# A change to a kernel

A Trainium2 kernel in raw Bass. Each change is traced through the code before it is run; then its result is given, and at the end why.

## The inputs

The reference program's inputs, by name, type and shape:

~~~text
x: float32 [8, 256, 256]
ctx_1024: float32 [8, 77, 256]
L0_attn_W_qkv: float32 [256, 768]
L0_attn_W_proj: float32 [256, 256]
L0_attn_b_proj: float32 [256]
L0_xattn_wq: float32 [256, 256]
L0_xattn_bq: float32 [256]
L0_xattn_wk: float32 [256, 256]
L0_xattn_bk: float32 [256]
L0_xattn_wv: float32 [256, 256]
L0_xattn_bv: float32 [256]
L0_xattn_wo: float32 [256, 256]
L0_xattn_bo: float32 [256]
L0_ffn_Wg: float32 [8, 256]
L0_ffn_W1: float32 [8, 682, 256]
L0_ffn_W2: float32 [8, 682, 256]
L0_ffn_W3: float32 [8, 256, 682]
L1_attn_ln_gamma: float32 [256]
L1_attn_ln_beta: float32 [256]
L1_attn_Wq: float32 [256, 1024]
L1_attn_Wk: float32 [256, 1024]
L1_attn_Wv: float32 [256, 1024]
L1_attn_Wo: float32 [1024, 256]
L1_xattn_Wv: float32 [16, 16]
L1_xattn_Wk: float32 [16, 16]
L1_xattn_Wq: float32 [16, 16]
L1_xattn_Wo: float32 [256, 256]
L1_xattn_bo: float32 [256]
L1_ffn_Wr: float32 [8, 256]
L1_ffn_W1: float32 [8, 1024, 256]
L1_ffn_b1: float32 [8, 1024]
L1_ffn_W2: float32 [8, 256, 1024]
L1_ffn_b2: float32 [8, 256]
~~~

## The kernel

This version passes the check below. Parts that the changes do not touch are left out, as marked.

~~~python
from contextlib import ExitStack
import concourse.bass as bass
from concourse import mybir
P = 128
ALU = mybir.AluOpType
ACT = mybir.ActivationFunctionType
AX = mybir.AxisListType
F32 = mybir.dt.float32
BF16 = mybir.dt.bfloat16
I32 = mybir.dt.int32
U32 = mybir.dt.uint32
B, S, D = 8, 256, 256
SC = 77
HEADS = 16
QT_N = S // P
DT = D // P
TILES = B * QT_N
# ... lines 18 to 20 left out
NB = 4
HALF_WINDOW = 64
MASKED = -1.0e30
EXPERTS = 8
TOP = 2
REGION = TILES
SPARES = QT_N * TOP + 1
TABLE_BLOCKS = EXPERTS * REGION + SPARES
TOKENS = B * S
TOKEN, GATE, FIRST_EXPERT, ROW = D, D + 1, D + 3, D + 4
def count(per_batch, b, j):
    return (b + 1) * per_batch + j + 1
def attention(nc, name, env, dh, windowed=False, cross=False, affine=None, q_scale=1.0,
# ... lines 34 to 36 left out
    X, ident, identb, neg_half, eps = env["X"], env["ident"], env["identb"], env["neg_half"], env["eps"]
    wmask = env.get("wmask")
# ... lines 39 to 41 left out
    G = 2 if cross else 1
# ... lines 43 to 46 left out
    first_key = (0, HALF_WINDOW) if windowed else (0, 0)
# ... lines 48 to 52 left out
    NT = NG // GP
    NF_OUT = NT + 1
    NV = 1 if cross else S // P
# ... lines 56 to 73 left out
    plan = {}
    start = 2
    if cross:
        plan = {1: [("f", ("ct", 0))], 2: [("f", ("xt", 0))], 3: [("f", qev[0]), ("k", kev[0])], 4: [("k", kev[1])],
                6: [("k", kev[2])]}
    else:
        plan[start] = [("f", ("xt", 0))]
# ... lines 81 to 87 left out
    with ExitStack() as stack:
        def sb(n, shape, dt=F32):
            return stack.enter_context(nc.sbuf_tensor(f"{name}_{n}", shape, dt))
        used = []
        def sem(n):
            used.append(nc.alloc_semaphore(f"{name}_{n}"))
            return used[-1]
        ps_s = stack.enter_context(nc.psum_tensor(f"{name}_ps_s", [P, 2, 512], F32))
        ps_t = stack.enter_context(nc.psum_tensor(f"{name}_ps_t", [P, 2, 512], F32))
        ps_o = stack.enter_context(nc.psum_tensor(f"{name}_ps_o", [P, 512], F32))
        RING = 1 if route else 2
        ps_f = stack.enter_context(nc.psum_tensor(f"{name}_ps_f", [P, RING, 512], F32))
        ps_r = stack.enter_context(nc.psum_tensor(f"{name}_ps_r", [P, 512], F32)) if route else None
        ps_k = stack.enter_context(nc.psum_tensor(f"{name}_ps_k", [P, 512], F32))
        stats = sb("stats", [P, QT_N, 6])
        mv = sb("mv", [P, QT_N, 2])
        veps = sb("veps", [P, QT_N])
        rstd = sb("rstd", [P, QT_N])
        carrier = sb("carrier", [P, 1])
        xn = sb("xn", [P, QT_N, D])
        xt = sb("xt", [P, DT, S])
# ... lines 109 to 111 left out
        k_m = [sb(f"k_m{i}", [P, HEADS, keys]) for i in range(2)]
        v_w = dv if dh == 16 else dh
        v_s = [sb(f"v_s{i}", [P, NV, HEADS, v_w]) for i in range(2)]
        pitch = S + HALF_WINDOW if windowed else width
        prob = sb("prob", [P, NB, QT_N * G, pitch])
# ... lines 117 to 121 left out
        o_t = sb("o_t", [P, NT, S])
        stats_done, var_done, rstd_done, xn_done = sem("stats"), sem("var"), sem("rstd"), sem("xn")
# ... lines 124 to 126 left out
        scores_done, max_done = sem("scores"), sem("max")
        exp_done, rtot_done, norm_done = sem("exp"), sem("rtot"), sem("norm")
        turned, turned_free = sem("turned"), [sem("turned_free0"), sem("turned_free1")]
# ... lines 130 to 133 left out
        bias_done, veps_done, carried = sem("bias"), sem("veps"), sem("carried")
# ... lines 135 to 139 left out
            index, index_f = sb("index", [P, QT_N, 8], U32), sb("index_f", [P, QT_N, TOP])
# ... lines 141 to 179 left out
        with nc.Block() as block:
# ... lines 181 to 530 left out
            def _(eng):
# ... lines 532 to 596 left out
                def tail(b, par):
                    if route:
# ... lines 599 to 603 left out
                        eng.wait_ge(scattered[1], (B // 2 + 1) * 64)
                run(step, front, tail, eng)
            @block.tensor
            def _(eng):
                for s, n in ((front_done, NF), (keys_done, NK), (scores_done, NU), (turned, NU), (out_done, NO)):
                    eng.sem_inc(s, n)
                if route:
                    eng.sem_inc(r_filled, 3)
# ... lines 612 to 627 left out
                def front_event(nb, par, ev):
# ... lines 629 to 632 left out
                    if ev[0] == "xt":
                        eng.wait_ge(xn_done, count(QT_N, nb, QT_N - 1))
# ... lines 635 to 643 left out
                    elif ev[0] == "q":
                        eng.wait_ge(front_free, count(NF, nb, f_at[("xt", 0)]))
                        for cc in range(per_bank):
                            ins = project(bank[:, cc * S:(cc + 1) * S], wq, (ev[1] * per_bank + cc) * P, P, xt)
                    else:
                        eng.wait_ge(front_free, count(NF, nb, f_at[("xt", 0)]))
# ... lines 650 to 658 left out
                def key_event(nb, par, ev):
# ... lines 660 to 663 left out
                    else:
                        eng.wait_ge(front_free, count(NF, nb, f_at[("xt", 0)]))
# ... lines 666 to 675 left out
                def scores(nb, par, j):
                    eng.wait_ge(exp_done, count(NU, nb, j - 2))
                    c = j * G // hpc
                    last_k = c if cross else c // per_bank
                    eng.wait_ge(keys_free, count(NK, nb, last_k))
                    eng.wait_ge(front_free, count(NF, nb, f_at[("q", c // per_bank)]))
                    for q in range(QT_N):
                        n = G * width
                        out = ps_s[:, j % 2, q * n:(q + 1) * n]
                        k0 = first_key[q]
                        h = head_of(j * G)
                        rhs = k_m[par][:, h:h + 3:2, :] if cross else k_m[par][:, h, k0:k0 + width]
                        ins = eng.matmul(out, q_t[par][:, c, q * P:(q + 1) * P], rhs, start=True, stop=not windowed)
                        if windowed:
                            ins = eng.matmul(out, identb[:, :], wmask[:, q, :], start=False, stop=True)
                    ins.then_inc(scores_done, 1)
                def turn(b, par, j):
# ... lines 693 to 705 left out
                    ins.then_inc(turned, 1)
                def values(b, par, g):
# ... lines 708 to 744 left out
                def step_values(kind, b, par, i):
                    if kind != "first" and i % UG == 0 and i >= UG:
                        values(b, par, i // UG - 1)
                    if kind in ("mid", "last") and i == 0:
                        values(b - 1, 1 - par, NG - 1)
                def route_step(b, par, i):
                    if not route or i not in (3, 4, 6):
                        return
                    e = (3, 4, 6).index(i)
                    eng.wait_ge(r_emptied, count(3, b, e - 1))
                    if e == 0:
                        eng.wait_ge(r_xn_done, count(1, b, 0))
                        for c in range(DT):
                            for q in range(QT_N):
                                ins = eng.transpose(ps_r[:, c * S + q * P:c * S + (q + 1) * P],
                                                    xr[:, par, q, c * P:(c + 1) * P], ident[:, :])
                    elif e == 1:
# ... lines 762 to 764 left out
                                                 route["wr"][:, t, :], start=(t == 0), stop=(t == DT - 1))
                    else:
                        eng.wait_ge(both_done, count(1, b, 0))
                        w = QT_N * EXPERTS
                        for a, m in enumerate((route["before"], route["ones"])):
                            ins = eng.matmul(ps_r[:, a * w:(a + 1) * w], m[:, :], both[:, :, :].rearrange("p q e -> p (q e)"),
                                             start=True, stop=True)
                    ins.then_inc(r_filled, 1)
                def tail(b, par):
                    values(b, par, NG - 1)
                    projection(b)
                    for i in range(NU):
                        route_step(b, par, i)
                def projection(b):
                    eng.wait_ge(out_free, count(NF_OUT, b, NT - 1))
                    for q in range(QT_N):
                        for g in range(NT):
                            ins = eng.matmul(ps_o[:, q * D:(q + 1) * D], o_t[:, g, q * P:(q + 1) * P], wo[:, g, :],
# ... lines 783 to 788 stand in the diff
    X, ident, neg_half, eps = env["X"], env["ident"], env["neg_half"], env["eps"]
    gamma, beta = affine
    DH = 64
    QUAD = 4
    STEPS = HEADS // QUAD
    RING = 2 * QUAD
    KT = S // P
    FIRST = ["x", "q0", "k0"]
    REST = ["k1", "q1", "v0", "v1", "v2", "v3", "q2"]
    PLAN = [[[(0, "k2")], [(-1, "o0")], [(-1, "o1")], []],
            [[(1, "x"), (0, "q3")], [(0, "k3")], [(1, "q0")], []],
            [[(1, "k0")], [(1, "k1")], [(1, "q1")], [(1, "v0")]],
            [[(1, "v1")], [(1, "v2")], [(1, "v3")], [(1, "q2")]]]
    steps = [(b, s) for b in range(B) for s in range(STEPS)]
    def plan(b, s, k):
        return [(b + n, e) for n, e in PLAN[s][k] if 0 <= b + n < B]
    events = [(0, e) for e in FIRST + REST] + [e for b, s in steps for k in range(QUAD) for e in plan(b, s, k) if e[1][0] != "o"]
    at = {ev: g for g, ev in enumerate(events)}
    on_scalar = [e[0] in "xq" for _, e in events]
    with ExitStack() as stack:
        def sb(n, shape, dt=F32):
            return stack.enter_context(nc.sbuf_tensor(f"{name}_{n}", shape, dt))
        used = []
        def sem(n):
            used.append(nc.alloc_semaphore(f"{name}_{n}"))
            return used[-1]
        ps_s = stack.enter_context(nc.psum_tensor(f"{name}_ps_s", [P, QUAD, 512], F32))
        ps_t = stack.enter_context(nc.psum_tensor(f"{name}_ps_t", [P, 512], F32))
        ps_o = stack.enter_context(nc.psum_tensor(f"{name}_ps_o", [P, 512], F32))
        ps_f = stack.enter_context(nc.psum_tensor(f"{name}_ps_f", [P, 2, 512], F32))
        stats, mv = sb("stats", [P, QT_N, 6]), sb("mv", [P, QT_N, 2])
        veps, rstd = sb("veps", [P, QT_N]), sb("rstd", [P, QT_N])
        xn, xt = sb("xn", [P, QT_N, D]), [sb(f"xt{i}", [P, DT, S]) for i in range(2)]
        q_t = [sb(f"q_t{i}", [P, HEADS // 2, S]) for i in range(2)]
        k_t = [sb(f"k_t{i}", [P, HEADS // 2, S]) for i in range(2)]
        v_s = [sb(f"v_s{i}", [P, KT, HEADS, DH]) for i in range(2)]
        prob = sb("prob", [P, RING, QT_N, S])
        nmax, total, rtot = (sb(n, [P, RING, QT_N]) for n in ("nmax", "total", "rtot"))
        prob_t = [sb(f"prob_t{i}", [P, QUAD, 512]) for i in range(2)]
        o_t = [sb(f"o_t{i}", [P, HEADS // 2, S]) for i in range(2)]
        stats_done, var_done, veps_done, rstd_done, xn_done = (sem(n) for n in ("stats", "var", "veps", "rstd", "xn"))
        made = sem("made")
        taken_scalar, taken_vector = sem("taken_scalar"), sem("taken_vector")
        scores_done, max_done, exp_done = sem("scores"), sem("max"), sem("exp")
        rtot_done, norm_done, turned = sem("rtot"), sem("norm"), sem("turned")
        even_out, odd_out = sem("even_out"), sem("odd_out")
        values_done, o_out = sem("values"), sem("o_out")
        projected, added = sem("projected"), sem("added")
# ... lines 837 to 847 left out
        with nc.Block() as block:
            @block.vector
            def _(eng):
                def norm(b, part):
                    tiles = range(b * QT_N, (b + 1) * QT_N)
                    if part == 0:
                        eng.wait_ge(x_back[b], 16)
                        for q, t in enumerate(tiles):
                            eng.bn_stats(stats[:, q, :], X[:, t, :]).then_inc(stats_done, 1)
                        eng.wait_ge(stats_done, (b + 1) * QT_N)
                        for q in range(QT_N):
                            ins = eng.bn_aggr(mv[:, q, :], stats[:, q, :])
                        ins.then_inc(var_done, 1)
                    else:
                        eng.wait_ge(rstd_done, b + 1)
                        if b:
                            eng.wait_ge(made, at[b - 1, "x"] + 1)
                        for q, t in enumerate(tiles):
                            ins = eng.tensor_scalar(xn[:, q, :], X[:, t, :], mv[:, q, 0:1], rstd[:, q:q + 1], ALU.subtract, ALU.mult)
                        ins.then_inc(xn_done, 1)
                def take(b, e):
                    if e[0] not in "kv":
                        return
                    g, n = at[b, e], int(e[1])
                    eng.wait_ge(made, g + 1)
                    if e[0] == "k":
                        dst = k_t[b % 2][:, 2 * n:2 * n + 2, :]
                        src = ps_f[:, g % 2, :].rearrange("p (c s) -> p c s", c=2)
                    else:
                        dst = v_s[b % 2][:, n // 2, n % 2 * 8:n % 2 * 8 + 8, :]
                        src = ps_f[:, g % 2, :].rearrange("p (h d) -> p h d", d=DH)
                    eng.tensor_copy(dst, src).then_inc(taken_vector, 1)
                def maximum(b, s, k):
                    j = head(b, s, k)
                    eng.wait_ge(scores_done, j + 1)
                    src = ps_s[:, k, :].rearrange("p (q s) -> p q s", q=QT_N)
                    eng.tensor_reduce(nmax[:, j % RING, :], src, AX.X, ALU.max, negate=True).then_inc(max_done, 1)
                def totals(b, s, pair):
                    j = head(b, s, 2 * pair)
                    eng.wait_ge(exp_done, j + 2)
                    eng.reciprocal(rtot[:, j % RING:j % RING + 2, :], total[:, j % RING:j % RING + 2, :]).then_inc(rtot_done, 1)
                def turned_out(b, s, k):
                    eng.wait_ge(turned, head(b, s, k) + 1)
                    eng.tensor_copy(prob_t[s % 2][:, k, :], ps_t[:, :]).then_inc(even_out, 1)
                def add_projection(b):
                    eng.wait_ge(projected, b + 1)
                    xb = X[:, b * QT_N:(b + 1) * QT_N, :]
                    eng.tensor_tensor(xb, xb, ps_o[:, :].rearrange("p (q d) -> p q d", q=QT_N), ALU.add).then_inc(added, 1)
# ... lines 896 to 929 left out
            def _(eng):
                def take(b, e):
                    if e[0] not in "xq":
                        return
                    g = at[b, e]
                    eng.wait_ge(made, g + 1)
                    src = ps_f[:, g % 2, :].rearrange("p (c s) -> p c s", c=2)
                    if e == "x":
                        for c in range(DT):
                            ins = eng.activation(xt[b % 2][:, c, :], src[:, c, :], ACT.Identity, bias=beta[:, c:c + 1], scale=gamma[:, c:c + 1])
                    else:
                        n = int(e[1])
                        ins = eng.activation(q_t[b % 2][:, 2 * n:2 * n + 2, :], src, ACT.Copy, scale=q_scale)
                    ins.then_inc(taken_scalar, 1)
                def exponentials(b, s, k):
                    j = head(b, s, k)
                    eng.wait_ge(max_done, j + 1)
# ... lines 947 to 949 left out
                    ins.then_inc(exp_done, 1)
                def out(b, s):
                    eng.wait_ge(values_done, nth(b, s))
                    eng.activation(o_t[b % 2][:, 2 * s:2 * s + 2, :], ps_o[:, :].rearrange("p (c s) -> p c s", c=2), ACT.Copy).then_inc(o_out, 1)
                def turned_out(b, s, k):
                    eng.wait_ge(turned, head(b, s, k) + 1)
                    eng.activation(prob_t[s % 2][:, k, :], ps_t[:, :], ACT.Copy).then_inc(odd_out, 1)
# ... lines 957 to 987 left out
                def spread(b):
                    eng.wait_ge(var_done, b + 1)
                    eng.tensor_tensor(veps[:, :], mv[:, :, 1], eps[:, 0:QT_N], ALU.add).then_inc(veps_done, 1)
                    eng.wait_ge(veps_done, b + 1)
                    eng.tensor_tensor(rstd[:, :], veps[:, :], neg_half[:, 0:QT_N], ALU.pow).then_inc(rstd_done, 1)
# ... lines 993 to 1039 left out
                def scores(b, s):
                    taken(eng, (b, f"q{s}"))
                    taken(eng, (b, f"k{s}"))
                    for pair in range(2):
                        j = head(b, s, 2 * pair)
                        if j >= QUAD:
                            eng.wait_ge(exp_done, j - QUAD + 2)
                        for q in range(QT_N):
                            for k in range(2):
                                rows = slice(k * DH, (k + 1) * DH)
                                ins = eng.matmul(ps_s[:, 2 * pair + k, q * S:(q + 1) * S], q_t[b % 2][rows, 2 * s + pair, q * P:(q + 1) * P],
                                                 k_t[b % 2][rows, 2 * s + pair, :], start=True, stop=True)
                                if q == QT_N - 1:
                                    ins.then_inc(scores_done, 1)
# ... lines 1054 to 1063 left out
                def values(b, s):
                    n = nth(b, s)
                    eng.wait_ge(even_out, 2 * n)
                    eng.wait_ge(odd_out, 2 * n)
                    if s == 0:
                        taken(eng, (b, "v3"))
                        if b:
                            eng.wait_ge(added, b)
                    if n > 1:
                        eng.wait_ge(o_out, n - 1)
                    for pair in range(2):
                        for c in range(KT):
                            for k in range(2):
                                ins = eng.matmul(ps_o[k * DH:(k + 1) * DH, pair * S:(pair + 1) * S], v_s[b % 2][:, c, 4 * s + 2 * pair + k, :],
                                                 prob_t[s % 2][:, 2 * pair + k, c * S:(c + 1) * S], start=(c == 0), stop=(c == KT - 1))
                    ins.then_inc(values_done, 1)
# ... lines 1080 to 1108 left out
LISTED = MAX_BLOCKS + 2
def expert_weights(nc, stack, name, columns, tiles, wa, wd, b1=None, b2=None):
    def sb(n, shape):
        return stack.enter_context(nc.sbuf_tensor(f"{name}_{n}", shape, F32))
# ... lines 1113 to 1129 left out
    def tb(n, shape, dt=F32):
# ... lines 1131 to 1153 left out
        linked(eng.tensor_tensor_scan(cum_f[:, 1:EXPERTS + 1], env["ones"][:, 0:EXPERTS], blocks_f[:, :], 0.0,
                                      ALU.mult, ALU.add))
        eng.tensor_copy(base_i[:, :], cum_f[:, :])
        linked(eng.tensor_scalar(blocks_f[:, :], blocks_f[:, :], -1.0, float(REGION), ALU.mult, ALU.add))
        shape = [P, LISTED, EXPERTS - 1]
# ... lines 1159 to 1172 left out
def moe(nc, name, env, gated, weights, listed, route=None, afterwards=None):
    ident = env["ident"]
    CHUNKS = 3 if gated else 4
    n_w = weights["loads"]
    used = list(listed["sems"])
    def sem(n):
        used.append(nc.alloc_semaphore(f"{name}_{n}"))
        return used[-1]
# ... lines 1181 to 1186 left out
    with ExitStack() as inner:
        def tb(n, shape, dt=F32):
            return inner.enter_context(nc.sbuf_tensor(f"{name}_{n}", shape, dt))
# ... lines 1190 to 1193 left out
        ps_y = inner.enter_context(nc.psum_tensor(f"{name}_ps_y", [P, 512], F32))
# ... lines 1195 to 1197 left out
        rows = tb("rows", [P, ROW])
# ... lines 1199 to 1202 left out
        turn, carried = tb("turn", [P, 1]), sem("carried")
# ... lines 1204 to 1211 left out
        cleared, through = sem("cleared"), sem("through")
        def experts_loop(eng, body, after=None):
# ... lines 1214 to 1229 left out
        with nc.Block() as block:
# ... lines 1231 to 1254 left out
            def _(eng):
                eng.dma_start(table[(TABLE_BLOCKS - 1) * P:TABLE_BLOCKS * P, :], route["zero"][:, 0, :]).then_inc(y_stored, 16)
                eng.wait_ge(route["kept"], 16 * B)
                eng.memset(turn[:, :], 0.0).then_inc(carried, 1)
                def carry(n):
                    eng.wait_ge(carried, n + 1)
                    eng.tensor_tensor(turn[:, :], env["eps"][:, 0:1], env["eps"][:, 0:1], ALU.add).then_inc(carried, 1)
                def body(n, par, pair, place, e):
                    eng.wait_ge(y_done, count(1, n, 0))
                    carry(n)
                    eng.indirect_dma_start(route["sums"], bass.IndirectOffsetOnAxis(ap=token[:, 0:1], axis=0), y[:, :], None,
                                           bounds_check=TOKENS - 1, oob_is_err=False, compute_op=ALU.add).then_inc(y_stored, 16)
                experts_loop(eng, body)
                last = eng.value_load(base_i[0:1, EXPERTS:EXPERTS + 1], min_val=EXPERTS, max_val=MAX_BLOCKS)
                eng.wait_ge(y_stored, (last + 1) * 16)
                carry(last)
# ... lines 1271 to 1342 left out
            def _(eng):
                if gated:
                    eng.sem_inc(hid_done, CHUNKS)
                    eng.memset(hid[:, CHUNKS - 1, P:2 * P], 0.0).then_inc(cleared, 1)
                    eng.wait_ge(cleared, 1)
                eng.sem_inc(y_done, 1)
                eng.sem_inc(about_taken, 1)
# ... lines 1350 to 1353 left out
                def take_about(n):
                    eng.wait_ge(rows_landed, (n + 1) * 16)
                    eng.tensor_copy(about[:, :], rows[:, D:ROW]).then_inc(about_taken, 1)
# ... lines 1357 to 1381 left out
                def body(n, par, pair, place, e):
# ... lines 1383 to 1393 left out
                    if not gated:
                        linked(eng.tensor_tensor(plain_y[:, :], made, b_down[par][:, :], ALU.add), n, 2)
                        made = plain_y[:, :]
                    eng.tensor_scalar(y[:, :], made, gate[:, 0:1], None, ALU.mult).then_inc(y_done, 1)
                experts_loop(eng, body)
    nc.clear_and_free_semaphores(used)
    nc.all_engine_barrier()
OUT_NAME = "out_0_dram"
def decoder(nc, a):
    with ExitStack() as stack:
        def sb(n, shape, dt=F32):
            return stack.enter_context(nc.sbuf_tensor(n, shape, dt))
        def sem(n):
            return nc.alloc_semaphore(n)
        X = sb("X", [P, TILES, D])
        ident, identb = sb("ident", [P, P]), sb("identb", [P, P], BF16)
        hmask16, hmask64 = sb("hmask16", [P, 8]), sb("hmask64", [P, 2])
        wmask = sb("wmask", [P, QT_N, S - HALF_WINDOW], BF16)
        neg_half, eps = sb("neg_half", [P, QT_N]), sb("eps", [P, QT_N])
        env = dict(X=X, ident=ident, identb=identb, hmask16=hmask16, hmask64=hmask64, wmask=wmask, neg_half=neg_half, eps=eps)
        before, ones = sb("before", [P, P]), sb("ones", [P, P])
        numbers, regions = sb("numbers", [P, LISTED]), sb("regions", [P, EXPERTS])
        env.update(ones=ones, numbers=numbers, regions=regions)
        zero = sb("zero", [P, 1, ROW])
        row_numbers, from_end = sb("row_numbers", [P, TABLE_BLOCKS]), sb("from_end", [P, TILES])
        env.update(row_numbers=row_numbers)
        taken = [sb(f"taken{i}", [P, EXPERTS]) for i in range(2)]
        wq0, wk0, wv0 = sb("wq0", [P, DT, D]), sb("wk0", [P, DT, D]), sb("wv0", [P, DT, D])
        wo0, bo0 = sb("wo0", [P, DT, D]), sb("bo0", [P, D])
# ... lines 1423 to 1431 left out
        consts, cleared, x_first, x_rest = sem("consts"), sem("cleared"), sem("x_first"), sem("x_rest")
        w0_landed, w1_landed, w3_landed = sem("w0_landed"), sem("w1_landed"), sem("w3_landed")
        wr_landed, ln_landed = sem("wr_landed"), sem("ln_landed")
        bias_scaled, zeroed = sem("bias_scaled"), sem("zeroed")
        kept, x_back = [sem(f"kept{i}") for i in range(2)], [sem(f"x_back{b}") for b in range(B)]
        table = nc.dram_tensor("expert_table", [ROWS, ROW], F32, kind="Internal").ap()
        sums0 = nc.dram_tensor("sums0", [TOKENS, D], F32, kind="Internal").ap()
# ... lines 1439 to 1441 left out
        with nc.Block() as block:
            @block.vector
            def _(eng):
                for m in (wq3, wk3, wv3):
                    eng.memset(m[:, :, :], 0.0).then_inc(cleared, 1)
                eng.memset(zero[:, :, :], 0.0).then_inc(cleared, 1)
            @block.gpsimd
            def _(eng):
# ... lines 1450 to 1454 left out
                for m in (ident, identb):
                    linked(eng.memset(m[:, :], 0.0))
                    linked(eng.affine_select(out=m[:, :], in_=m[:, :], compare_op=ALU.not_equal, fill=1.0, base=0,
                                             pattern=[[-1, P]], channel_multiplier=1))
                for m, w in ((hmask16, 16), (hmask64, 64)):
                    linked(eng.memset(m[:, :], 1.0))
                    linked(eng.affine_select(out=m[:, :], in_=m[:, :], compare_op=ALU.is_ge, fill=0.0, base=0,
                                             pattern=[[-w, P // w]], channel_multiplier=1))
                    linked(eng.affine_select(out=m[:, :], in_=m[:, :], compare_op=ALU.is_ge, fill=0.0, base=w - 1,
                                             pattern=[[w, P // w]], channel_multiplier=-1))
                linked(eng.memset(wmask[:, :, :], 0.0))
                for q in range(QT_N):
                    apart = q * (P - HALF_WINDOW)
                    m = wmask[:, q, :]
                    for sign in (1, -1):
                        linked(eng.affine_select(out=m, in_=m, compare_op=ALU.is_ge, fill=MASKED,
                                                 base=HALF_WINDOW - sign * apart, pattern=[[sign, S - HALF_WINDOW]],
                                                 channel_multiplier=-sign))
# ... lines 1473 to 1475 left out
                linked(eng.affine_select(out=before[:, :], in_=ones[:, :], compare_op=ALU.is_gt, fill=0.0,
                                         base=0, pattern=[[1, P]], channel_multiplier=-1))
                linked(eng.iota(numbers[:, :], pattern=[[1, LISTED]], base=0, channel_multiplier=0,
                                allow_small_or_imprecise_dtypes=True))
                linked(eng.iota(row_numbers[:, :], pattern=[[P, TABLE_BLOCKS]], base=0, channel_multiplier=1,
                                allow_small_or_imprecise_dtypes=True))
                linked(eng.iota(from_end[:, :], pattern=[[-P, TILES]], base=TOKENS, channel_multiplier=-1,
                                allow_small_or_imprecise_dtypes=True))
                for m in (regions, *taken):
                    linked(eng.iota(m[:, :], pattern=[[REGION * P, EXPERTS]], base=0, channel_multiplier=0,
                                    allow_small_or_imprecise_dtypes=True))
            @block.scalar
            def _(eng):
                for dst, w in ((wq0, "wq0"), (wk0, "wk0"), (wv0, "wv0"), (wo0, "wo0")):
                    eng.dma_start(dst[:, :, :], tiled(a[w])).then_inc(w0_landed, 16)
                eng.dma_start(bo0[:, :], a["bo0"].unsqueeze(0).to_broadcast([P, D])).then_inc(w0_landed, 16)
            @block.sync
            def _(eng):
                eng.dma_start(X[:, 0:QT_N, :], x_v[:, 0:QT_N, :]).then_inc(x_first, 16)
                eng.dma_start(X[:, QT_N:TILES, :], x_v[:, QT_N:TILES, :]).then_inc(x_rest, 16)
        def later_loads(eng):
            def column(dst, v, s):
                eng.dma_start(dst[:, :], v.rearrange("(t p) -> p t", p=P), allow_slow_non_contiguous=True).then_inc(s, 16)
            def row(dst, v, s):
                eng.dma_start(dst[:, :], v.unsqueeze(0).to_broadcast([P, D])).then_inc(s, 16)
# ... lines 1501 to 1505 left out
            row(bo1, a["bo1"], w1_landed)
            for dst, w in ((wq2, "wq2"), (wk2, "wk2"), (wv2, "wv2"), (wo2, "wo2")):
                eng.dma_start(dst[:, :, :], tiled(a[w])).then_inc(w2_landed, 16)
            eng.wait_ge(cleared, 4)
            eng.dma_start(table[0:ROWS - SPARES * P, :].rearrange("(k p) d -> p k d", p=P), zero[:, :, :].to_broadcast([P, ROWS // P - SPARES, ROW])
                          ).then_inc(zeroed, 16)
            for dst, w in ((wr0, "wr0"), (wr1, "wr1")):
                eng.dma_start(dst[:, :, :], tiled(a[w])).then_inc(wr_landed, 16)
            column(gamma, a["gamma"], ln_landed)
            column(beta, a["beta"], ln_landed)
            for dst, w in ((wq3, "wq3"), (wk3, "wk3"), (wv3, "wv3")):
                for h in range(HEADS):
                    r = h % 8 * 16
                    eng.dma_start(dst[r:r + 16, h // 8, h * 16:(h + 1) * 16], a[w]).then_inc(w3_landed, 16)
            eng.dma_start(wo3[:, :, :], tiled(a["wo3"])).then_inc(w3_landed, 16)
            row(bo3, a["bo3"], w3_landed)
        W0, W1, W3 = 5 * 16, 8 * 16, (3 * HEADS + 2) * 16
# ... lines 1523 to 1530 stand in the diff
                eng.wait_ge(w1_landed, W1)
                eng.activation(bq1s[:, :], bq1[:, :], ACT.Copy, scale=16 ** -0.5).then_inc(bias_scaled, 1)
                eng.wait_ge(bias_scaled, 1)
        def load_tokens(eng):
            summed = sums0.rearrange("(t p) d -> p t d", p=P)
            for b in range(B):
                tiles = slice(b * QT_N, (b + 1) * QT_N)
                eng.dma_start(X[:, tiles, :], summed[:, tiles, :]).then_inc(x_back[b], 16)
        def first_experts(weights):
            def loads(eng):
                for e in range(2):
                    weights["load"](eng, e, e)
            return loads
        with ExitStack() as inner:
            weights = expert_weights(nc, inner, "L0f", GATED_COLUMNS, GATED_TILES, a["w12_0"], a["w3_0"])
            listed = block_list(nc, inner, "L0r", env, routes[0])
            attention(nc, "L0x", env, dh=16, cross=True, q_scale=16 ** -0.5, wq=wq1, wk=wk1, wv=wv1, wo=wo1, bq=bq1s,
                      bk=bk1, bv=bv1, bo=bo1, ctx_dram=a["ctx"], w_landed=((w1_landed, W1), (wr_landed, 32)),
                      route=routes[0], other_loads=first_experts(weights))
            moe(nc, "L0f", env, True, weights, listed, route=routes[0], afterwards=load_tokens)
        attention_quads(nc, "L1a", env, wq2, wk2, wv2, wo2, (gamma, beta), 1 / 8, ((w2_landed, 64), (ln_landed, 32)), x_back)
        with ExitStack() as inner:
            weights = expert_weights(nc, inner, "L1f", PLAIN_TILES * P, PLAIN_TILES, a["w1_1"], a["w2_1"], a["b1_1"], a["b2_1"])
            listed = block_list(nc, inner, "L1r", env, routes[1])
            attention(nc, "L1x", env, dh=16, cross=True, q_scale=D ** -0.5, wq=wq3, wk=wk3, wv=wv3, wo=wo3, bo=bo3,
                      ctx_dram=a["ctx"], w_landed=((w3_landed, W3),), route=routes[1],
                      other_loads=first_experts(weights))
            moe(nc, "L1f", env, False, weights, listed, route=routes[1])
def kernel(**inputs):
# ... lines 1560 to 1566 left out
    for at, tail_at, w in ((0, TAIL_AT, i["L0_ffn_W1"]), (full, 0, i["L0_ffn_W2"])):
        up0[:, :, at:at + full] = w[:, 0:full].transpose(0, 2, 1)
# ... lines 1569 to 1595 left out
~~~

## The check

Each version is built for the chip and then run in the instruction-level simulator with its race detector on. The run must end, and the outputs must be finite and agree with the reference within bounds. A version can fail by a data race, a semaphore race, a deadlock, NaN or inf, wrong values, a read of memory that it has not written, or a refusal by the build. The simulator fills memory that was never written with NaN and refuses most reads of bytes that still belong to an earlier tile.

## Change 1, to the kernel above

~~~diff
--- before.py
+++ after.py
@@ -783,6 +783,347 @@
                                              start=(g == 0), stop=(g == NT - 1))
                     ins.then_inc(out_done, 1)
                 run(step, front, tail, eng)
+        nc.clear_and_free_semaphores(used)
+        nc.all_engine_barrier()
+def attention_banded(nc, name, env, q_scale, wq, wk, wv, wo, bo, x_landed, w_landed, other_loads):
+    X, ident, neg_half, eps = env["X"], env["ident"], env["neg_half"], env["eps"]
+    DH, GROUPS, UNITS = 16, 4, 4
+    W = S - HALF_WINDOW
+    KT = S // P
+    first_key = (0, HALF_WINDOW)
+    BANKS = 7
+    PLAN = [[(1, "k")], [(1, "q")], [(-1, "o")], [(1, "v"), (2, "x")]]
+    FIRST, REST = ["x", "k", "q"], [(0, "v"), (1, "x")]
+    units = B * UNITS
+    def plan(u):
+        return [(u // UNITS + n, e) for n, e in PLAN[u % UNITS] if 0 <= u // UNITS + n < B]
+    def part(u):
+        return u // UNITS, u % UNITS // 2, u % 2
+    turns = [("e", 0, e) for e in FIRST] + [("s", 0, r) for r in range(GROUPS)] + [("e", *e) for e in REST]
+    for u in range(units):
+        if u + 1 < units:
+            turns += [("s", u + 1, r) for r in range(GROUPS)]
+        turns += [("m", u, 0)] + [("e", *e) for e in plan(u)] + [("p", u, r) for r in range(GROUPS)]
+    turns.append(("e", B - 1, "o"))
+    at = {t: i for i, t in enumerate(turns)}
+    by_scalar = [t[1:] for t in turns if t[0] == "e" and t[2] in "xqv"]
+    by_vector = [t[1:] for t in turns if t[0] == "e" and t[2] == "k"]
+    with ExitStack() as stack:
+        def sb(n, shape, dt=F32):
+            return stack.enter_context(nc.sbuf_tensor(f"{name}_{n}", shape, dt))
+        used = []
+        def sem(n):
+            used.append(nc.alloc_semaphore(f"{name}_{n}"))
+            return used[-1]
+        ring = [stack.enter_context(nc.psum_tensor(f"{name}_ps{i}", [P, 512], F32)) for i in range(BANKS)]
+        ps_o = stack.enter_context(nc.psum_tensor(f"{name}_ps_o", [P, 512], F32))
+        mask, minus, ones = sb("mask", [P, 2]), sb("minus", [P, 2]), sb("ones", [P, 2, 2 * DH])
+        scale, none = sb("scale", [P, 2]), sb("none", [P, 1])
+        band = sb("band", [P, QT_N, W])
+        stats, mv = sb("stats", [P, QT_N, 6]), sb("mv", [P, QT_N, 2])
+        veps, rstd = sb("veps", [P, QT_N]), sb("rstd", [P, QT_N])
+        xn, xt = sb("xn", [P, QT_N, D]), sb("xt", [P, DT, S])
+        q_m = [[sb(f"q_m{i}{v}", [P, 2, S]) for v in range(2)] for i in range(2)]
+        k_m = [[sb(f"k_m{i}{v}", [P, 2, S]) for v in range(2)] for i in range(2)]
+        v_s = [sb(f"v_s{i}", [P, KT, HEADS, 2 * DH]) for i in range(2)]
+        masked = sb("masked", [P, W])
+        tops = [sb(f"tops{i}", [P, QT_N, P]) for i in range(UNITS)]
+        prob = [sb(f"prob{i}", [P, GROUPS, KT, W]) for i in range(2)]
+        rsum, o_t = sb("rsum", [P, S]), sb("o_t", [P, 2, S])
+        built, cleared = sem("built"), sem("cleared")
+        stats_done, var_done, veps_done, rstd_done, xn_done = (sem(n) for n in ("stats", "var", "veps", "rstd", "xn"))
+        made, out_scalar, out_vector = sem("made"), sem("out_scalar"), sem("out_vector")
+        scores_done, masked_done, max_done = sem("scores"), sem("masked"), sem("max")
+        tops_turned, shifted = sem("tops_turned"), sem("shifted")
+        turned, exp_done, banded = sem("turned"), sem("exp"), sem("banded")
+        values_done, rsum_done, o_out = sem("values"), sem("rsum"), sem("o_out")
+        projected, added, biased = sem("projected"), sem("added"), sem("biased")
+        events = [t[1:] for t in turns if t[0] == "e" and t[2] != "o"]
+        def bank(*turn):
+            return ring[at[turn] % BANKS]
+        def wait_out(eng, b, e):
+            if e == "o":
+                eng.wait_ge(added, b + 1)
+            elif e == "k":
+                eng.wait_ge(out_vector, by_vector.index((b, e)) + 1)
+            else:
+                eng.wait_ge(out_scalar, by_scalar.index((b, e)) + 1)
+        def wait_free(eng, *turn):
+            if at[turn] < BANKS:
+                return
+            kind, u, r = turns[at[turn] - BANKS]
+            if kind == "e":
+                wait_out(eng, u, r)
+            elif kind == "s":
+                eng.wait_ge(max_done, u * GROUPS + r + 1)
+            elif kind == "m":
+                eng.wait_ge(shifted, u + 1)
+            else:
+                eng.wait_ge(exp_done, u * GROUPS + r + 1)
+        def odd_even(v):
+            return v.rearrange("p (a two) (half d) -> p a (two half) d", two=2, half=2)[:, :, 0::3, :]
+        with nc.Block() as block:
+            @block.sync
+            def _(eng):
+                other_loads(eng)
+            @block.vector
+            def _(eng):
+                for i in range(2):
+                    eng.memset(v_s[i][:, :, :, :], 0.0).then_inc(cleared, 1)
+                for i in range(UNITS):
+                    eng.memset(tops[i][:, :, :], 0.0).then_inc(cleared, 1)
+                for v in range(2):
+                    other = slice(DH * (1 - v), DH * (1 - v) + 1)
+                    eng.tensor_reduce(mask[:, v:v + 1], env["hmask16"][:, v::2], AX.X, ALU.add).then_inc(built, 1)
+                    eng.tensor_reduce(minus[:, v:v + 1], ident[:, DH * (1 - v)::2 * DH], AX.X, ALU.add, negate=True).then_inc(built, 1)
+                    eng.memset(ones[:, v, :], 0.0).then_inc(built, 1)
+                    eng.wait_ge(built, 4 * v + 3)
+                    eng.memset(ones[:, v, v * DH:(v + 1) * DH], 1.0).then_inc(built, 1)
+                eng.memset(none[:, :], 0.0).then_inc(built, 1)
+                eng.wait_ge(built, 9)
+                eng.tensor_scalar(scale[:, :], mask[:, :], float(q_scale), None, ALU.mult).then_inc(built, 1)
+                eng.tensor_copy(band[:, :, :], env["wmask"][:, :, :]).then_inc(built, 1)
+                def norm(b, half):
+                    tiles = range(b * QT_N, (b + 1) * QT_N)
+                    if half == 0:
+                        for q, t in enumerate(tiles):
+                            eng.bn_stats(stats[:, q, :], X[:, t, :]).then_inc(stats_done, 1)
+                        eng.wait_ge(stats_done, (b + 1) * QT_N)
+                        for q in range(QT_N):
+                            ins = eng.bn_aggr(mv[:, q, :], stats[:, q, :])
+                        ins.then_inc(var_done, 1)
+                    else:
+                        eng.wait_ge(rstd_done, b + 1)
+                        if b:
+                            eng.wait_ge(made, events.index((b - 1, "x")) + 1)
+                        for q, t in enumerate(tiles):
+                            ins = eng.tensor_scalar(xn[:, q, :], X[:, t, :], mv[:, q, 0:1], rstd[:, q:q + 1], ALU.subtract, ALU.mult)
+                        ins.then_inc(xn_done, 1)
+                def take(b, e):
+                    if e == "k":
+                        eng.wait_ge(made, events.index((b, e)) + 1)
+                        for v in range(2):
+                            ins = eng.tensor_scalar(k_m[b % 2][v][:, :, :], bank("e", b, e)[:, :].rearrange("p (c s) -> p c s", c=2),
+                                                    mask[:, v:v + 1], minus[:, v:v + 1], ALU.mult, ALU.add)
+                        ins.then_inc(out_vector, 1)
+                    elif e == "o":
+                        eng.wait_ge(projected, b + 1)
+                        eng.wait_ge(biased, b + 1)
+                        xb = X[:, b * QT_N:(b + 1) * QT_N, :]
+                        eng.tensor_tensor(xb, xb, bank("e", b, e)[:, :].rearrange("p (q d) -> p q d", q=QT_N), ALU.add).then_inc(added, 1)
+                def maximum(u, r):
+                    b, c, v = part(u)
+                    n = u * GROUPS + r
+                    eng.wait_ge(scores_done, n + 1)
+                    at_row = 2 * DH * r + DH * (1 - v)
+                    for q in range(QT_N):
+                        k = n * QT_N + q
+                        if k:
+                            eng.wait_ge(masked_done, k)
+                        ins = eng.tensor_tensor_reduce(masked[:, :], bank("s", u, r)[:, q * W:(q + 1) * W], band[:, q, :], 1.0, -3.0e38,
+                                                       ALU.add, ALU.max, tops[u % UNITS][:, q, at_row:at_row + 1]).then_inc(masked_done, 1)
+                    eng.wait_ge(masked_done, (n + 1) * QT_N)
+                    eng.sem_inc(max_done, 1)
+                def shift(u):
+                    b, c, v = part(u)
+                    eng.wait_ge(tops_turned, u + 1)
+                    q = q_m[b % 2][v][:, c, :]
+                    eng.tensor_tensor(q, q, bank("m", u, 0)[:, 0:S], ALU.add).then_inc(shifted, 1)
+                def sums(b, c):
+                    eng.wait_ge(values_done, 2 * (b * 2 + c + 1))
+                    eng.reciprocal(rsum[:, :], ps_o[:, S:2 * S]).then_inc(rsum_done, 1)
+                def out(b, c):
+                    eng.wait_ge(rsum_done, b * 2 + c + 1)
+                    if c == 0 and b:
+                        eng.wait_ge(projected, b)
+                    eng.tensor_tensor(o_t[:, c, :], ps_o[:, 0:S], rsum[:, :], ALU.mult).then_inc(o_out, 1)
+                for s, v in x_landed[:1]:
+                    eng.wait_ge(s, v)
+                norm(0, 0)
+                norm(0, 1)
+                for s, v in x_landed[1:]:
+                    eng.wait_ge(s, v)
+                norm(1, 0)
+                eng.wait_ge(built, 11)
+                eng.wait_ge(cleared, 2 + UNITS)
+                for e in FIRST:
+                    take(0, e)
+                norm(1, 1)
+                for r in range(GROUPS):
+                    maximum(0, r)
+                for u in range(units):
+                    b, c, v = part(u)
+                    whole = part(u - 2)[:2] if v == 1 and u > 1 else None
+                    if whole:
+                        sums(*whole)
+                    shift(u)
+                    for r in range(GROUPS):
+                        if u + 1 < units:
+                            maximum(u + 1, r)
+                        if whole and r == 1:
+                            out(*whole)
+                    for e in plan(u):
+                        take(*e)
+                    if b + 2 < B and u % UNITS == 1:
+                        norm(b + 2, 0)
+                    if b + 2 < B and u % UNITS == 2:
+                        norm(b + 2, 1)
+                sums(B - 1, 1)
+                out(B - 1, 1)
+                take(B - 1, "o")
+            @block.scalar
+            def _(eng):
+                eng.wait_ge(built, 11)
+                def take(b, e):
+                    if e not in "xqv":
+                        return
+                    eng.wait_ge(made, events.index((b, e)) + 1)
+                    src = bank("e", b, e)[:, :].rearrange("p (c s) -> p c s", c=2)
+                    if e == "x":
+                        ins = eng.activation(xt[:, :, :], src, ACT.Copy)
+                    elif e == "q":
+                        for v in range(2):
+                            ins = eng.activation(q_m[b % 2][v][:, :, :], src, ACT.Identity, bias=none[:, 0:1], scale=scale[:, v:v + 1])
+                    else:
+                        eng.wait_ge(cleared, 2)
+                        for t in range(KT):
+                            ins = eng.activation(odd_even(v_s[b % 2][:, t, :, :]), src[:, t, :].rearrange("p (a two d) -> p a two d", two=2, d=DH),
+                                                 ACT.Copy)
+                    ins.then_inc(out_scalar, 1)
+                def exponential(u, r):
+                    eng.wait_ge(turned, u * GROUPS + r + 1)
+                    if u >= 2:
+                        eng.wait_ge(values_done, u - 1)
+                    eng.activation(prob[u % 2][:, r, :, :], bank("p", u, r)[:, 0:KT * W].rearrange("p (t w) -> p t w", t=KT),
+                                   ACT.Exp).then_inc(exp_done, 1)
+                for e in FIRST:
+                    take(0, e)
+                for e in REST:
+                    take(*e)
+                for u in range(units):
+                    for e in plan(u):
+                        take(*e)
+                    for r in range(GROUPS):
+                        exponential(u, r)
+            @block.gpsimd
+            def _(eng):
+                def spread(b):
+                    eng.wait_ge(var_done, b + 1)
+                    eng.tensor_tensor(veps[:, :], mv[:, :, 1], eps[:, 0:QT_N], ALU.add).then_inc(veps_done, 1)
+                    eng.wait_ge(veps_done, b + 1)
+                    eng.tensor_tensor(rstd[:, :], veps[:, :], neg_half[:, 0:QT_N], ALU.pow).then_inc(rstd_done, 1)
+                def window(u, r):
+                    eng.wait_ge(exp_done, u * GROUPS + r + 2)
+                    for t in range(KT):
+                        for sign, cols in ((1, slice(0, HALF_WINDOW * (1 + t))), (-1, slice(HALF_WINDOW * (1 + t), W))):
+                            n = cols.stop - cols.start
+                            p = prob[u % 2][:, r:r + 2, t, cols]
+                            base = HALF_WINDOW * (1 - t) + cols.start if sign == 1 else HALF_WINDOW * (1 + t) - cols.start
+                            ins = eng.affine_select(out=p, in_=p, compare_op=ALU.is_ge, fill=0.0, base=base,
+                                                    pattern=[[0, 2], [sign, n]], channel_multiplier=-sign)
+                    ins.then_inc(banded, 1)
+                def bias(b):
+                    xb = X[:, b * QT_N:(b + 1) * QT_N, :]
+                    eng.wait_ge(xn_done, b + 1)
+                    eng.tensor_tensor(xb, xb, bo[:, :].unsqueeze(1).to_broadcast([P, QT_N, D]), ALU.add).then_inc(biased, 1)
+                for b in range(2):
+                    spread(b)
+                for u in range(units):
+                    if u % UNITS == 0:
+                        bias(u // UNITS)
+                    for r in range(0, GROUPS, 2):
+                        window(u, r)
+                    if u % UNITS == 1 and u // UNITS + 2 < B:
+                        spread(u // UNITS + 2)
+            @block.tensor
+            def _(eng):
+                for s, v in w_landed:
+                    eng.wait_ge(s, v)
+                eng.wait_ge(cleared, 2 + UNITS)
+                eng.wait_ge(built, 11)
+                def make(b, e):
+                    out = bank("e", b, e)
+                    wait_free(eng, "e", b, e)
+                    if e == "x":
+                        eng.wait_ge(xn_done, b + 1)
+                        for c in range(DT):
+                            for q in range(QT_N):
+                                ins = eng.transpose(out[:, c * S + q * P:c * S + (q + 1) * P], xn[:, q, c * P:(c + 1) * P], ident[:, :])
+                    elif e == "o":
+                        eng.wait_ge(o_out, 2 * (b + 1))
+                        for q in range(QT_N):
+                            for c in range(2):
+                                ins = eng.matmul(out[:, q * D:(q + 1) * D], o_t[:, c, q * P:(q + 1) * P], wo[:, c, :], start=(c == 0), stop=(c == 1))
+                    else:
+                        wait_out(eng, b, "x")
+                        for c in range(2):
+                            for t in range(DT):
+                                lhs, rhs = (xt[:, t, c * P:(c + 1) * P], wv[:, t, :]) if e == "v" else (
+                                    (wq if e == "q" else wk)[:, t, c * P:(c + 1) * P], xt[:, t, :])
+                                ins = eng.matmul(out[:, c * S:(c + 1) * S], lhs, rhs, start=(t == 0), stop=(t == DT - 1))
+                    ins.then_inc(projected if e == "o" else made, 1)
+                def rows(r):
+                    return slice(2 * DH * r, 2 * DH * (r + 1))
+                def scores(u):
+                    b, c, v = part(u)
+                    wait_out(eng, b, "q")
+                    wait_out(eng, b, "k")
+                    for r in range(GROUPS):
+                        wait_free(eng, "s", u, r)
+                    for q in range(QT_N):
+                        for r in range(GROUPS):
+                            ins = eng.matmul(bank("s", u, r)[:, q * W:(q + 1) * W], q_m[b % 2][v][rows(r), c, q * P:(q + 1) * P],
+                                             k_m[b % 2][v][rows(r), c, first_key[q]:first_key[q] + W], start=True, stop=True)
+                            if q == QT_N - 1:
+                                ins.then_inc(scores_done, 1)
+                def turn_tops(u):
+                    wait_free(eng, "m", u, 0)
+                    eng.wait_ge(max_done, (u + 1) * GROUPS)
+                    for q in range(QT_N):
+                        ins = eng.transpose(bank("m", u, 0)[:, q * P:(q + 1) * P], tops[u % UNITS][:, q, :], ident[:, :])
+                    ins.then_inc(tops_turned, 1)
+                def turned_scores(u):
+                    b, c, v = part(u)
+                    eng.wait_ge(shifted, u + 1)
+                    for r in range(GROUPS):
+                        wait_free(eng, "p", u, r)
+                    for t in range(KT):
+                        for r in range(GROUPS):
+                            ins = eng.matmul(bank("p", u, r)[:, t * W:(t + 1) * W], k_m[b % 2][v][rows(r), c, t * P:(t + 1) * P],
+                                             q_m[b % 2][v][rows(r), c, first_key[t]:first_key[t] + W], start=True, stop=True)
+                            if t == KT - 1:
+                                ins.then_inc(turned, 1)
+                def values(u):
+                    b, c, v = part(u)
+                    eng.wait_ge(banded, (u + 1) * GROUPS // 2)
+                    if v == 0:
+                        wait_out(eng, b, "v")
+                        if u:
+                            eng.wait_ge(o_out, u // 2)
+                    for summed in range(2):
+                        for t in range(KT):
+                            for r in range(GROUPS):
+                                o = summed * S + first_key[t]
+                                lhs = ones[:, v, :] if summed else v_s[b % 2][:, t, c * 8 + 2 * r + v, :]
+                                ins = eng.matmul(ps_o[rows(r), o:o + W], lhs, prob[u % 2][:, r, t, :], start=(v == 0 and not summed and t == 0),
+                                                 stop=(v == 1 and t == KT - 1), skip_group_check=True)
+                    ins.then_inc(values_done, 1)
+                for e in FIRST:
+                    make(0, e)
+                scores(0)
+                for e in REST:
+                    make(*e)
+                for u in range(units):
+                    if u + 1 < units:
+                        scores(u + 1)
+                    turn_tops(u)
+                    for e in plan(u):
+                        make(*e)
+                    turned_scores(u)
+                    if u:
+                        values(u - 1)
+                values(units - 1)
+                make(B - 1, "o")
         nc.clear_and_free_semaphores(used)
         nc.all_engine_barrier()
 def attention_quads(nc, name, env, wq, wk, wv, wo, affine, q_scale, w_landed, x_back):
@@ -1523,8 +1864,8 @@
         routes = [dict(wr=wr, taken=t, experts=numbers[:, 0:EXPERTS], before=before, ones=ones, from_end=from_end,
                        table=table, zero=zero, zeroed=((zeroed, 16),), sums=sums, kept=k)
                   for wr, t, sums, k in ((wr0, taken[0], sums0, kept[0]), (wr1, taken[1], a["out"].rearrange("b s d -> (b s) d"), kept[1]))]
-        attention(nc, "L0a", env, dh=16, windowed=True, q_scale=16 ** -0.5, wq=wq0, wk=wk0, wv=wv0, wo=wo0, bo=bo0,
-                  x_landed=((x_first, 16), (x_rest, 16)), w_landed=((w0_landed, W0),), other_loads=later_loads)
+        attention_banded(nc, "L0a", env, 16 ** -0.5, wq0, wk0, wv0, wo0, bo0, ((x_first, 16), (x_rest, 16)),
+                         ((w0_landed, W0),), later_loads)
         with nc.Block() as block:
             @block.scalar
             def _(eng):
~~~

### Trace

1. The diff by hunk.
   - Hunk one first supplies the end of `attention` (clear and barrier).
   - It then adds `attention_banded`: eight PSUM banks (`ring` of 7, `ps_o`); SBUF `mask`, `minus`, `ones`, `scale`, `band`, `q_m`, `k_m`, `v_s`, `tops`, `prob`, `rsum`, `o_t`; about twenty semaphores; and programs for sync, vector, scalar, gpsimd and tensor.
   - Hunk two replaces the L0a call. `wo0, bo0` arrive as `wo, bo`, and `w_landed` is `((w0_landed, W0),)` with W0 = 80.

2. Space. PSUM holds 7 + 1 banks of 2 KiB, which is all eight. The largest new SBUF pieces are `prob` 12288 bytes, `q_m` and `k_m` 8192 each, `v_s` 8192 and `tops` 4096. They live only inside the function's stack. The growth is not near a limit that can be formed from the print.

3. Setup counts on vector. For v=0 the count `built` reaches 3, `wait_ge(built, 3)` passes, and the ones memset makes 4. For v=1 the wait is 7, then 8. `none` makes 9, `scale` and `band` make 11. `cleared` reaches 2 + 4 = 6. Tensor waits for both 6 and 11; scalar waits for 11, and for `cleared` 2 before `v_s`. These close.

4. Is the max shift aimed at the right row? For v=0, `mask` keeps partitions 0–15 of each 32 and `minus` is -1 at 32r+16. `at_row = 32r + 16` matches. `k_m` there is 0·k − 1, and `q_m` is 0 until `shift` adds the turned maximum. The plain scores are unchanged and the turned ones lose the maximum. `tops[u % 4]` always serves the same v, so the other columns stay 0. Closed.

5. Window. For t=0, columns 0–63 keep 64+j−p ≥ 0, and columns 64–191 keep p−(j−64) ≥ 0. For t=1, query 64+j and key 128+p need j ≥ p and j ≤ 128+p. The code has base 0 on columns 0–127 and base 0 from column 128. Both are right. `exp_done` waits are 4u+2 and 4u+4 for r = 0 and 2, which cover both rows taken.

6. Ring. Turns: x0,k0,q0 are 0–2, s0 3–6, v0 7, x1 8, s1 9–12, m0 13, k1 14, p0 15–18, s2 19–22, m1 23, q1 24, p1 25–28. s2 needs turns 12–15: `max_done` 8, `shifted` 1, k1 out, `exp_done` 1. Vector does `shift(0)`, `maximum(1, *)`, take k1; scalar does exp(0,0). All come from earlier tensor work. A middle trip, s4 at 38–41, needs 31–34: s3, m2 and p2 r0, all issued before. Closed.

7. Could `values` and the vector loop lock? At u=3 vector does `sums(0,0)` with `values_done` ≥ 2; tensor issued values(1) in trip 2. values(2), in trip 3, needs `o_out` 1, given after maximum(4,1), whose scores were issued at the start of trip 3. The 'o' of batch 0 at u=6 needs `o_out` 2, given in vector trip 5. At the end, u=31 takes part(29) = (7,0), and the tail takes (7,1) before the last projection. No cycle.

8. Written bits in `ps_o`. Each r has start at v=0, summed 0, t=0, on one quadrant, clearing its bank there. The sums half then overwrites. Columns 0–191 and 64–255 add where they overlap. Under the Trainium skill's "PSUM — Partial Sum Buffer" page, clearing is per bank and quadrant and clear bits overwrite, so one start serves both halves. v=1 adds with zero padding for the other head. The r matmuls are column tiles in separate quadrants; scores use row tiles, but each r has its own bank.

9. Reused SBUF.
   - k2 goes to `k_m[0]` at u=4, after `made`, which PE completes after turned_scores(3) (the skill states matmuls complete in program order).
   - q2 follows at u=5. v2 goes to `v_s[0]` at u=7, after values(5); its last reader was values(3).
   - `xt` takes x2 at u=3 after v1 was made.
   - `prob` waits `values_done` u−1 from u=2.
   - `rsum` is rewritten only after a values pair that waited on `o_out`.

10. Normalisation. `var_done`, `rstd_done` and `xn_done` rise by one a batch. `spread(1)` waits `var_done` 2, from vector after norm(0,1) read `rstd`. norm(2,0) is at u=1, spread(2) after gpsimd's trip 1, norm(2,1) at u=2, x2 at u=3. Closed.

11. Weights and `bo`. Who orders the landing of `bo0` before its read? The writer is `eng.dma_start(bo0[:, :], ...).then_inc(w0_landed, 16)` on the scalar queue of an earlier block. The new reader is gpsimd: `eng.tensor_tensor(xb, xb, bo[:, :]...to_broadcast(...), ALU.add).then_inc(biased, 1)`.
    - `for s, v in w_landed: eng.wait_ge(s, v)` stands only in the tensor program.
    - Before `bias(0)` gpsimd waits `var_done` 1, `veps_done` 1, `var_done` 2, `veps_done` 2, then `xn_done` 1.

12. Do those waits carry the landing indirectly? `var_done` 2 comes from norm(1,0), after x_first and x_rest. `xn_done` 1 comes from norm(0,1), which needs only `rstd_done` 1. Neither waits on anything from tensor: the first vector wait on `made` is in take(0,"k"), after norm(1,0). So no chain leads from `w0_landed` to bias(0). The later `bias(1)` follows window(3), hence tensor work and the landing; only batch 0 is exposed.

13. Does the earlier block's end order it? The printed code still waits on x_first, x_rest and w0_landed after that block, so a block boundary is treated as not landing DMAs. X comes by a different DMA on the sync queue. The Trainium skill's "DMA: Bandwidth & Descriptors" page says only the full completion semaphore shows that data landed and nothing orders DMAs across engines, so x_rest says nothing of `bo0`. Gpsimd lines 1450–1454 and 1473–1475 are left out; nothing printed there shows a wait on w0_landed.

14. The other access of X: bias writes batch b after `xn_done` b+1, and the final add waits `biased` b+1 and `projected` b+1. That closes. `wo`, `wq`, `wk` and `wv` are read by tensor only, behind the wait.

15. Weighing: the loops, counts and masks hold. The one fault is the gpsimd read of `bo0` in bias(0), unordered with its DMA write on any chain printed. Timing may well make the value right, but the race detector should report the pair. It is met early, before any later result. The forecast is a data race.

Verdict before the run: it fails with a data race (chance of passing: 12 in 100).

### Result

The version failed with a data race.

~~~text
RaceCondition: Single-core race (core 0)
READ(bo0) without proper synchronization with prior op WRITE(bo0) that updates w0_landed to 80, but this READ only waited on w0_landed >= 0. The prior op is SDMA packets on HWDGE queue of Activation (qActDynamicHW) engines 0,1,2,3,4,5,6,7,8,9,10,11,12,13,14,15 (#4 on engine 0).
Prior Instruction I-126 : ACT DMACopy out=[dt.float32@bo0_set:[[256, 128], [1, 256]]] in=[dt.float32@in_bo0_dram_set:[[0, 128], [1, 256]]] queue=qActDynamicHW mode=Copy oob_is_err=True cce_op=AluOpType.bypass single_packet=False ant_dge_precooked=True  update:S[w0_landed]+=16
Current Instruction I-1854 :  PL TensorTensor wait:S[L0a_xn]>=1 out=[dt.float32@X_set:[[4096, 128], [1, 512]]] in=[dt.float32@X_set:[[4096, 128], [1, 512]], dt.float32@bo0_set:[[256, 128], [0, 2], [1, 256]]] op=AluOpType.add  update:S[L0a_biased]++1
~~~

## Trying a fix

Steps 11 to 13 found this. The write is I-126 on qActDynamicHW, raising `w0_landed` to 80; the read is Pool's I-1854, whose printed wait is `L0a_xn` >= 1. The gpsimd program needs its own `w_landed` wait before its first `bias`, as tensor has.

~~~diff
--- before.py
+++ after.py
@@ -1029,4 +1029,6 @@
                 for b in range(2):
                     spread(b)
+                for s, v in w_landed:
+                    eng.wait_ge(s, v)
                 for u in range(units):
                     if u % UNITS == 0:
~~~

The wait for 80 counts all five loads on `w0_landed`, `bo0` included, and stands before every `bias` on the engine that reads it. The loads were issued in an earlier block and depend on nothing here, so no deadlock arises; both `spread` calls still run first. No memory or bank is added. The remaining risk is a second fault in the long new function that the early race hid, such as wrong values in the banded softmax. Chance of passing: 86 in 100.

The patched version passed the check.

The run confirms the ordering: with the wait in the gpsimd program, the check reports no race and the values agree; the patched version was not run on a chip. The patch cures the fault. It holds back only gpsimd work from `bias(0)` on, leaves both `spread` calls ahead of the wait, and keeps the whole change. A wait inside `bias` would serve as well.

## Why change 1 failed

The deciding rule comes from the Trainium skill's "DMA: Bandwidth & Descriptors": only the full completion count means that the data landed. A wait on tensor covers gpsimd only where a chain leads from tensor's work to the read. Before the change, `bo0` was passed to `attention`, which also received `w_landed`; its read and the waits there are left out, but that version passed, so likely one of them covered the read.

A chip could add stale bytes to batch 0 of X. The skill therefore makes this a real hazard, though early issue of the DMA may often hide it (not run).

The trace in hindsight. Steps 11 and 12 decided it and hold: "stands only in the tensor program", then the walk showing that `var_done` 2 and `xn_done` 1 need no `made`. Recounted: W0 = 80, turns s4 at 38–41 needing 31–34, `values_done` 2 for `sums(0,0)`, `prob` 12288 bytes, and the window bases all agree.

Step 13 inferred from the passing style that the block end does not land DMAs; for this DMA on the Activation queue the message confirms it, since the write from the earlier block still raced. It also noted left-out gpsimd lines; the message's wait of 0 settles that none of them orders the read. The pass of the patched version supports steps 3 to 10 under the simulator only.

To carry over. When a rewrite gives a DMA-loaded operand, such as a bias, a new reader, check that the reading engine waits on the load's full semaphore count, directly or through a chain, before its first read; a wait on another engine covers only what follows from that engine's work.
